# Eight gather slots per loop trip, with window-relative destinations and a chunk-wide iota in place of the node-wide one

A Trainium2 kernel in raw Bass, reviewed for correctness before it was run.

## The reference

~~~python
import numpy as np
import jax
import jax.numpy as jnp
def _softmax(x, axis=-1):
    return jax.nn.softmax(x, axis=axis)
def _gelu(x):
    return jax.nn.gelu(x, approximate=True)
def _silu(x):
    return jax.nn.silu(x)
def _sigmoid(x):
    return jax.nn.sigmoid(x)
def _layernorm(x, axis=-1, eps=1e-05):
    m = jnp.mean(x, axis=axis, keepdims=True)
    v = jnp.var(x, axis=axis, keepdims=True)
    return (x - m) / jnp.sqrt(v + eps)
def _scatter_add(tgt, idx, src, axis=0):
    return tgt.at[idx].add(src)
def _segment_sum(src, seg, n):
    return jax.ops.segment_sum(src, seg, n)
kernel_name = 'mk_gnn_resnorm_d2_gnn_r8_f2a292'
def setup_inputs(seed: int=0):
    np.random.seed(seed)
    _w = jnp.asarray
    def _rec_inputs():
        import jax
        import jax.numpy as jnp
        _gk = jax.random.key(seed)
        x = -0.000202 + 1 * jax.random.normal(jax.random.fold_in(_gk, 1), (6250, 128), jnp.float32)
        src = jax.random.randint(jax.random.fold_in(_gk, 2), (200000,), 0, 6250, jnp.int32)
        dst = jax.random.randint(jax.random.fold_in(_gk, 3), (200000,), 0, 6250, jnp.int32)
        _o = jnp.argsort(dst, stable=True)
        src = src[_o]
        dst = dst[_o]
        edge_attr_16 = 0.000254156 + 0.999948 * jax.random.normal(jax.random.fold_in(_gk, 12), (200000, 16), jnp.float32)
        return (x, src, dst, edge_attr_16)
    x, src, dst, edge_attr_16 = _rec_inputs()
    def _L0_gnn_setup():
        import jax, jax.numpy as jnp
        import numpy as np
        N_NODES = 6250
        N_EDGES = 100000
        HIDDEN = 128
        EDGE_FEAT = 16
        N_LAYERS = 3
        key = jax.random.key(seed)
        ks = jax.random.split(key, 8)
        s1 = 1.0 / np.sqrt(HIDDEN + EDGE_FEAT)
        s2 = 1.0 / np.sqrt(HIDDEN)
        return {'x': jax.random.normal(ks[0], (N_NODES, HIDDEN), jnp.float32), 'edge_index': jax.random.randint(ks[1], (2, N_EDGES), 0, N_NODES, jnp.int32), 'edge_attr': jax.random.normal(ks[2], (N_EDGES, EDGE_FEAT), jnp.float32), 'W1': jax.random.normal(ks[3], (N_LAYERS, HIDDEN + EDGE_FEAT, HIDDEN), jnp.float32) * s1, 'b1': jnp.zeros((N_LAYERS, HIDDEN), jnp.float32), 'W2': jax.random.normal(ks[4], (N_LAYERS, HIDDEN, HIDDEN), jnp.float32) * s2, 'b2': jnp.zeros((N_LAYERS, HIDDEN), jnp.float32), 'Wself': jax.random.normal(ks[5], (N_LAYERS, HIDDEN, HIDDEN), jnp.float32) * s2, 'bself': jnp.zeros((N_LAYERS, HIDDEN), jnp.float32)}
    _L0_gnn_all = _L0_gnn_setup()
    _L0_gnn_in = {k: v for k, v in _L0_gnn_all.items() if k in ('W1', 'b1', 'W2', 'b2', 'Wself', 'bself')}
    del _L0_gnn_all
    def _L1_gnn_setup():
        import jax, jax.numpy as jnp
        import numpy as np
        N_NODES = 6250
        N_EDGES = 100000
        DIM = 128
        key = jax.random.key(seed)
        ks = jax.random.split(key, 8)
        scale = 1.0 / np.sqrt(DIM)
        z = jax.random.normal(ks[0], (N_NODES, DIM), dtype=jnp.float32)
        Wq = jax.random.normal(ks[1], (DIM, DIM), dtype=jnp.float32) * scale
        Wk = jax.random.normal(ks[2], (DIM, DIM), dtype=jnp.float32) * scale
        Wv = jax.random.normal(ks[3], (DIM, DIM), dtype=jnp.float32) * scale
        bq = jnp.zeros((DIM,), dtype=jnp.float32)
        bk = jnp.zeros((DIM,), dtype=jnp.float32)
        bv = jnp.zeros((DIM,), dtype=jnp.float32)
        src = jax.random.randint(ks[4], (N_EDGES,), 0, N_NODES, dtype=jnp.int32)
        dst = jax.random.randint(ks[5], (N_EDGES,), 0, N_NODES, dtype=jnp.int32)
        return {'z': z, 'Wq': Wq, 'bq': bq, 'Wk': Wk, 'bk': bk, 'Wv': Wv, 'bv': bv, 'src': src, 'dst': dst}
    _L1_gnn_all = _L1_gnn_setup()
    _L1_gnn_in = {k: v for k, v in _L1_gnn_all.items() if k in ('Wq', 'bq', 'Wk', 'bk', 'Wv', 'bv')}
    del _L1_gnn_all
    return {'x': x, 'src': src, 'dst': dst, 'edge_attr_16': edge_attr_16, 'L0_gnn_W1': _L0_gnn_in['W1'], 'L0_gnn_b1': _L0_gnn_in['b1'], 'L0_gnn_W2': _L0_gnn_in['W2'], 'L0_gnn_b2': _L0_gnn_in['b2'], 'L0_gnn_Wself': _L0_gnn_in['Wself'], 'L0_gnn_bself': _L0_gnn_in['bself'], 'L1_gnn_Wq': _L1_gnn_in['Wq'], 'L1_gnn_bq': _L1_gnn_in['bq'], 'L1_gnn_Wk': _L1_gnn_in['Wk'], 'L1_gnn_bk': _L1_gnn_in['bk'], 'L1_gnn_Wv': _L1_gnn_in['Wv'], 'L1_gnn_bv': _L1_gnn_in['bv']}
def reference(x, src, dst, edge_attr_16, L0_gnn_W1, L0_gnn_b1, L0_gnn_W2, L0_gnn_b2, L0_gnn_Wself, L0_gnn_bself, L1_gnn_Wq, L1_gnn_bq, L1_gnn_Wk, L1_gnn_bk, L1_gnn_Wv, L1_gnn_bv):
    import jax
    import jax.numpy as jnp
    def _L0_gnn_ref(x, edge_index, edge_attr, W1, b1, W2, b2, Wself, bself):
        import jax, jax.numpy as jnp
        import numpy as np
        N_NODES = 6250
        N_EDGES = 100000
        HIDDEN = 128
        EDGE_FEAT = 16
        N_LAYERS = 3
        src = edge_index[0]
        dst = edge_index[1]
        n = x.shape[0]
        ones = jnp.ones((src.shape[0], 1), x.dtype)
        cnt = jax.ops.segment_sum(ones, dst, num_segments=n)
        denom = jnp.maximum(cnt, 1.0)
        for l in range(W1.shape[0]):
            msg_in = jnp.concatenate([x[src], edge_attr], axis=1)
            h = jax.nn.relu(msg_in @ W1[l] + b1[l]) @ W2[l] + b2[l]
            aggr = jax.ops.segment_sum(h, dst, num_segments=n) / denom
            x = x @ Wself[l] + bself[l] + aggr
        return x
    def _L1_gnn_ref(z, Wq, bq, Wk, bk, Wv, bv, src, dst):
        import jax, jax.numpy as jnp
        import numpy as np
        N_NODES = 6250
        N_EDGES = 100000
        DIM = 128
        tau = 1.0 / np.sqrt(z.shape[-1] * 1.0)
        n = z.shape[0]
        q = z @ Wq + bq
        k = z @ Wk + bk
        v = z @ Wv + bv
        e = jnp.einsum('ed,ed->e', k[src], q[dst]) * jnp.asarray(tau, z.dtype)
        m = jax.ops.segment_max(e, dst, num_segments=n)
        m = jnp.where(jnp.isfinite(m), m, jnp.zeros_like(m))
        ex = jnp.exp(e - m[dst])
        denom = jax.ops.segment_sum(ex, dst, num_segments=n)
        num = jax.ops.segment_sum(ex[:, None] * v[src], dst, num_segments=n)
        h = num / jnp.where(denom > 0, denom, jnp.ones_like(denom))[:, None]
        return h
    edge_index = jnp.stack([src, dst])
    x = _layernorm(x + _L0_gnn_ref(x, edge_index, edge_attr_16, L0_gnn_W1, L0_gnn_b1, L0_gnn_W2, L0_gnn_b2, L0_gnn_Wself, L0_gnn_bself), axis=-1)
    x = _layernorm(x + _L1_gnn_ref(x, L1_gnn_Wq, L1_gnn_bq, L1_gnn_Wk, L1_gnn_bk, L1_gnn_Wv, L1_gnn_bv, src, dst), axis=-1)
    return x
_drawn_inputs = setup_inputs
def setup_inputs(seed=0):
    import zlib
    import numpy as np
    out = dict(_drawn_inputs(seed))
    spreads = {'L0_gnn_b1': (0.0, 0.1),
     'L0_gnn_b2': (0.0, 0.1),
     'L0_gnn_bself': (0.0, 0.1),
     'L1_gnn_bq': (0.0, 0.563),
     'L1_gnn_bk': (0.0, 0.8),
     'L1_gnn_bv': (0.0, 0.1)}
    factors = {}
    for name, (base, spread) in spreads.items():
        noise = np.random.default_rng([zlib.crc32(name.encode()), seed]).standard_normal(out[name].shape)
        drawn = base * np.exp(spread * noise) if base else spread * noise
        out[name] = jnp.asarray(drawn.astype(out[name].dtype))
    for name, factor in factors.items():
        out[name] = (out[name] * factor).astype(out[name].dtype)
    return out
~~~

## The kernel before

This version passed the check below.

Parts that the change does not touch are left out, as marked.

~~~python
from contextlib import ExitStack
import concourse.bass as bass
from concourse import mybir
P = 128
N_NODES, N_EDGES, D, DE, N_LAYERS = 6250, 200000, 128, 16, 3
TILES = 4
GROUP = P * TILES
SLOTS = 4
ROWS = 98
ROUNDS = 4
GROUPS = ROWS * ROUNDS
WIN = 32
CHUNK = 512
CHUNKS = 13
NODES = CHUNK * CHUNKS
NTILES = -(-N_NODES // P)
LAST_ROWS = N_NODES - (NTILES - 1) * P
KV = D + 3 * D // 2
PAD_DST = N_NODES
EPS = 1e-5
TAU = float(D) ** -0.5
MASKED = -1e30
NO_MAX = -1e20
# ... lines 24 to 26 left out
ALU = mybir.AluOpType
ACT = mybir.ActivationFunctionType
AX = mybir.AxisListType
def gnn_attention(nc, x, src, dst, edge_attr, W1, b1, W2, b2, Wself, bself, Wq, bq, Wk, bk, Wv, bv, out):
    ctx = ExitStack()
    with ctx:
        def sb(name, shape, dt=fp32):
            return ctx.enter_context(nc.sbuf_tensor(name, shape, dt))
        def ps(name, shape, dt=fp32):
            return ctx.enter_context(nc.psum_tensor(name, shape, dt))
        def sem(name):
            return ctx.enter_context(nc.semaphore(name))
        gather_rows = nc.dram_tensor("gather_rows", (NODES, D), fp32, kind="Internal").ap()
        kv_rows = nc.dram_tensor("kv_rows", (NODES, KV), fp32, kind="Internal").ap()
        z_rows = nc.dram_tensor("z_rows", (NODES, D), fp32, kind="Internal").ap()
        base_dram = nc.dram_tensor("base_dram", (ROUNDS, ROWS), i32, kind="Internal").ap()
        nodeT = sb("nodeT", [P, NODES])
        acc = sb("acc", [P, 2, NODES])
        maxB = sb("maxB", [P, NODES])
        iotaN = sb("iotaN", [P, NODES])
        dstT = sb("dstT", [P, GROUPS, TILES])
        srcT = sb("srcT", [P, GROUPS, TILES], i32)
        base_row = sb("base_row", [1, GROUPS + 2], i32)
        ident = sb("ident", [P, P])
        ones = sb("ones", [P, P])
        ones_h = sb("ones_h", [P, P], bf16)
        w1x = sb("w1x", [P, D])
        w1e = sb("w1e", [TILES * DE, TILES, D])
        w2 = sb("w2", [P, D])
        wself = sb("wself", [P, D])
        b1_row = sb("b1_row", [1, D])
        b2_row = sb("b2_row", [1, D])
# ... lines 59 to 89 left out
        ind = sb("ind", [P, CHUNK])
        x_stage = sb("x_stage", [P, CHUNK])
        group_den = sb("group_den", [P, WIN])
        tau_bq = sb("tau_bq", [P, 1])
        rows_out = sb("rows_out", [P, TILES, D])
        z_out = sb("z_out", [P, D])
        zT = sb("zT", [P, P])
        stats = sb("stats", [P, 6])
        mv = sb("mv", [P, 2])
        std = sb("std", [P, 1])
        rstd = sb("rstd", [P, 1])
        base_i = sb("base_i", [ROWS, ROUNDS], i32)
        eps_col = sb("eps_col", [P, 1])
        far_dst = sb("far_dst", [P, GROUPS, TILES])
        far_i = sb("far_i", [1, 1], i32)
        is_far = work[:, 0:GROUPS * TILES].rearrange("p (g j) -> p g j", g=GROUPS)
        base_all = work[:, GROUPS * TILES:GROUPS * TILES + GROUPS]
        base_all_i = work[:, GROUPS * TILES + GROUPS:GROUPS * TILES + 2 * GROUPS].bitcast(i32)
        wide = work[:, TILES * CHUNK:2 * TILES * CHUNK].rearrange("p (j w) -> p j w", j=TILES)
        zero_col = sb("zero_col", [P, 1])
        psA = ps("psA", [P, 512])
        psB = ps("psB", [P, 512])
        psC = ps("psC", [P, 512])
        psD = ps("psD", [P, 512])
        psE = ps("psE", [P, 512])
        psF = ps("psF", [P, 512])
        psG = ps("psG", [P, 512])
        psH = ps("psH", [P, 512])
# ... lines 118 to 166 left out
        s_x_in = sem("s_x_in")
        s_x_ps = sem("s_x_ps")
        s_x_sb = sem("s_x_sb")
        s_xs = sem("s_xs")
        s_z = sem("s_z")
        s_zT = sem("s_zT")
        s_zT_ps = sem("s_zT_ps")
        s_z_in = sem("s_z_in")
        s_z_st = sem("s_z_st")
        s_tau_bq = sem("s_tau_bq")
        s_outside, s_gmax, s_prob0, s_prob_rest, s_prob1, s_terms = [sem(n) for n in ("s_outside", "s_gmax", "s_prob0", "s_prob_rest", "s_prob1", "s_terms")]
        f_attr = sem("f_attr")
        f_attrT = sem("f_attrT")
        f_attrT_sb = sem("f_attrT_sb")
        f_gather = sem("f_gather")
        f_idx = sem("f_idx")
        f_onehot = sem("f_onehot")
        f_pre = sem("f_pre")
        f_relu = sem("f_relu")
        f_scatter = sem("f_scatter")
        f_term = sem("f_term")
        h_chain = sem("h_chain")
        h_diag = sem("h_diag")
        h_gather = sem("h_gather")
        h_idx = sem("h_idx")
# ... lines 192 to 219 left out
        FULL = N_EDGES // GROUP - 3 * ROWS
        REST = N_EDGES % GROUP
        with nc.Block() as block:
            @block.sync
            def _(sp):
                for n, table in enumerate((dst, src)):
# ... lines 226 to 229 left out
                    for r in range(ROUNDS - 1):
                        sp.dma_start(natural_i[:, r, :], table[r * ROWS * GROUP:(r + 1) * ROWS * GROUP]
                                     .rearrange("(p e) -> p e", e=GROUP)).then_inc(s_load, 16)
                    o = (ROUNDS - 1) * ROWS * GROUP
                    sp.dma_start(natural_i[0:FULL, 3, :], table[o:o + FULL * GROUP].rearrange("(p e) -> p e", e=GROUP)).then_inc(s_load, 16)
                    sp.dma_start(natural_i[FULL:FULL + 1, 3, 0:REST], table[o + FULL * GROUP:N_EDGES].rearrange("(p e) -> p e", p=1)).then_inc(s_load, 16)
                sp.wait_ge(s_nat, 3)
                with nc.allow_non_contiguous_dma(reason="392 numbers, once"):
# ... lines 238 to 246 left out
                act.dma_start(bkv_row[:, 0:D], bk.rearrange("(a f) -> a f", a=1)).then_inc(s_w, 16)
                act.dma_start(bkv_row[:, D:2 * D], bv.rearrange("(a f) -> a f", a=1)).then_inc(s_w, 16)
                act.dma_start(bq_col[:, :], bq.rearrange("(p a) -> p a", a=1)).then_inc(s_w, 16)
                act.wait_ge(s_w, 96)
            @block.gpsimd
            def _(pool):
                pool.memset(ident[:, :], 0.0).then_inc(s_const, 1)
                pool.memset(ones[:, :], 1.0)
                pool.memset(ones_h[:, :], 1.0)
                pool.wait_ge(s_const, 1)
                pool.affine_select(out=ident[:, :], in_=ident[:, :], compare_op=ALU.not_equal, fill=1.0, base=0,
                                   pattern=[[-1, P]], channel_multiplier=1).then_inc(s_const, 1)
                pool.iota(iotaN[:, :], pattern=[[1, NODES]], base=0, channel_multiplier=0,
                          allow_small_or_imprecise_dtypes=True).then_inc(s_const, 1)
                pool.memset(w1e[:, :, :], 0.0)
                pool.memset(attr[:, :, :], 0.0).then_inc(s_const, 1)
            @block.vector
            def _(dve):
                dve.sem_inc(s_slot_free, SLOTS)
                dve.sem_inc(f_scatter, 1)
                dve.sem_inc(h_mix, 1)
                nc.vector.memset(base_row[:, GROUPS:GROUPS + 2], 0)
                nc.vector.memset(eps_col[:, :], EPS)
                nc.vector.memset(zero_col[:, :], 0.0)
                nc.vector.memset(nodeT[:, :], 0.0)
                nc.vector.memset(acc[:, :, :], 0.0)
                nc.vector.memset(natural_i[:, 3, :], PAD_DST).then_inc(s_nat, 1)
# ... lines 274 to 291 left out
            def _(pe):
                pe.wait_ge(s_const, 2)
                for n in range(2):
                    pe.wait_ge(s_nat, 6 if n else 2)
                    for t in range(16):
                        r, j = t // 4, t % 4
                        if 16 * n + t >= 2:
                            pe.wait_ge(s_tc, 16 * n + t - 1)
                        nc.tensor.transpose(psX[t % 2][:, 0:ROWS], natural[:, r, j:GROUP:TILES], ident[0:ROWS, 0:ROWS]).then_inc(s_tp, 1)
        s_base, s_far_chain, s_far = sem("s_base"), sem("s_far_chain"), sem("s_far")
        with nc.Block() as block:
            @block.sync
            def _(sp):
                sp.dma_start(base_all_i[:, :], base_dram.rearrange("(a r) p -> a (r p)", a=1).to_broadcast([P, GROUPS])).then_inc(s_base, 16)
            @block.vector
            def _(dve):
                chain = Chain(dve, s_far_chain, 0)
                dve.wait_ge(s_base, 16)
                chain.link(nc.vector.tensor_copy(base_all[:, :], base_all_i[:, :]))
                chain.link(nc.vector.tensor_tensor(far_dst[:, :, :], dstT[:, :, :], base_all[:, :].unsqueeze(2).to_broadcast([P, GROUPS, TILES]), ALU.subtract))
                chain.link(nc.vector.tensor_scalar(is_far, far_dst[:, :, :], float(WIN), None, ALU.is_ge))
                chain.link(nc.vector.scalar_tensor_tensor(far_dst[:, :, :], dstT[:, :, :], 1.0, is_far, ALU.add, ALU.mult))
                chain.link(nc.vector.tensor_scalar(far_dst[:, :, :], far_dst[:, :, :], -1.0, None, ALU.add))
                chain.link(nc.vector.tensor_reduce(gmax[:, :], far_dst[:, :, :].rearrange("p g j -> p (g j)"), AX.X, ALU.max))
                chain.link(nc.vector.tensor_scalar(diag[:, :], ident[:, :], gmax[:, :], None, ALU.mult))
                dve.wait_ge(s_far, 1)
                chain.link(nc.vector.tensor_reduce(gmax[0:1, :], psA[0:1, 0:P], AX.X, ALU.max))
                chain.link(nc.vector.tensor_scalar(gmax[0:1, :], gmax[0:1, :], 0.0, None, ALU.is_ge))
                chain.link(nc.vector.tensor_copy(far_i[:, :], gmax[0:1, :]))
            @block.tensor
            def _(pe):
                pe.wait_ge(s_far_chain, 7)
                nc.tensor.matmul(psA[:, 0:P], ones[:, :], diag[:, :], start=True, stop=True).then_inc(s_far, 1)
        far = nc.values_load(far_i[0:1, 0:1], min_val=0, max_val=1)
        s_wl = sem("s_wl")
        with nc.Block() as block:
            @block.sync
            def _(sp):
                sp.dma_start(w1x[:, :], W1[0, 0:D, :]).then_inc(s_wl, 16)
                sp.dma_start(b1_row[:, :], b1[0:1, :]).then_inc(s_wl, 16)
                s = seq("x_in")
                def load(t, rows):
                    sp.wait_ge(seq("xT_ps"), t)
                    sp.dma_start(rows_in[0:rows, 0, :], x[bass.ds(t * P, rows), :]).then_inc(s, 16)
# ... lines 336 to 340 left out
            def _(pe):
                pe.wait_ge(s_wl, 32)
                def tile(t, rows):
# ... lines 344 to 346 left out
                    nc.tensor.matmul(psB[0:rows, 0:D], stage[:, 0:rows], w1x[:, :], start=True, stop=False)
                    nc.tensor.matmul(psB[0:rows, 0:D], ones[0:1, 0:rows], b1_row[:, :], start=False, stop=True).then_inc(seq("row0_ps"), 1)
                with pe.Fori(0, NTILES - 1) as t:
                    tile(t, P)
# ... lines 351 to 372 left out
        ITERS = GROUPS // SLOTS
        with nc.Fori(0, N_LAYERS) as layer:
            with nc.Block() as block:
                @block.sync
                def _(sp):
                    for j in range(TILES):
                        sp.dma_start(w1e[DE * j:DE * (j + 1), j, :], W1[bass.ds(layer, 1), D:D + DE, :].rearrange("a k f -> (a k) f")).then_inc(s_layer_w, 16)
                    def load(g, u, start, edges=GROUP):
                        sp.wait_ge(s_slot_free, layer * GROUPS + g + 1)
                        sp.dma_start(attr[0:edges // TILES, u, :],
                                     edge_attr[bass.ds(start, edges), :].rearrange("(p j) k -> p (j k)", j=TILES)).then_inc(s_attr[u], 16)
                    with sp.Fori(0, ITERS - 1) as it:
                        for u in range(SLOTS):
                            load(it * SLOTS + u, u, (it * SLOTS + u) * GROUP)
                    g = GROUPS - SLOTS
                    load(g, 0, g * GROUP)
                    load(g + 1, 1, (g + 1) * GROUP)
                    load(g + 2, 2, (g + 2) * GROUP, REST)
                    load(g + 3, 3, N_EDGES - GROUP)
                    hold(sp, s_layer_w, (layer + 1) * 64)
                @block.gpsimd
                def _(pool):
                    with pool.Fori(0, ITERS) as it:
                        for u in range(SLOTS):
                            hold(pool, s_idx, layer * GROUPS + it * SLOTS + u + 1)
                            for j in range(TILES):
                                nc.gpsimd.indirect_dma_start(msg[:, u, j, :], None, gather_rows[0:N_NODES, :],
                                                             bass.IndirectOffsetOnAxis(ap=idx[u][:, j:j + 1], axis=0)).then_inc(s_gather[u], 16)
                @block.scalar
                def _(act):
                    def copy_idx(g, u):
# ... lines 404 to 431 left out
                def _(pe):
# ... lines 433 to 435 left out
                    def edge_term(g, u):
                        pe.wait_ge(s_attrT_sb, layer * GROUPS + g + 1)
                        nc.tensor.matmul((psA, psB)[u % 2][:, :], attrT[:, u, :], w1e[:, :, :].rearrange("p j f -> p (j f)"),
                                         start=True, stop=True).then_inc(s_edge_term, 1)
                    def scatter(g, u):
                        n = layer * GROUPS + g + 1
# ... lines 442 to 469 left out
                def _(dve):
# ... lines 471 to 474 left out
                    def third_part(g, u):
                        dve.wait_ge(s_part1, layer * GROUPS + g + 1)
                        nc.vector.tensor_tensor(parts[:, u % 2, 2, :, :], msg[:, u, :, :], parts[:, u % 2, 1, :, :], ALU.subtract).then_inc(s_parts, 1)
                    def accumulate(g, u, base):
                        dve.wait_ge(s_scatter, layer * GROUPS + g + 1)
                        a = acc[:, :, bass.ds(base, WIN)]
                        nc.vector.tensor_tensor(a, a, (psE, psF)[u % 2][:, 0:2 * WIN].rearrange("p (c w) -> p c w", c=2), ALU.add).then_inc(s_slot_free, 1)
                    def step(it, u, base, base_before, first=False):
                        g = it * SLOTS + u
                        before = (u - 1) % SLOTS
                        m = msg[:, u, :, :].rearrange("p j f -> p (j f)")
                        dve.wait_ge(s_gather[u], (layer * ITERS + it + 1) * 64)
                        dve.wait_ge(s_edge_term, layer * GROUPS + g + 1)
                        nc.vector.tensor_tensor(m, (psA, psB)[u % 2][:, :], m, ALU.add).then_inc(s_pre, 1)
                        if not first:
                            third_part(g - 1, before)
                        nc.vector.tensor_tensor(onehot[:, u % 2, :, :],
                                                iotaN[:, bass.ds(base, WIN)].unsqueeze(1).to_broadcast([P, TILES, WIN]),
                                                dstT[:, bass.ds(g, 1), :].rearrange("p a j -> p j a").to_broadcast([P, TILES, WIN]),
                                                ALU.is_equal).then_inc(s_onehot, 1)
                        dve.wait_ge(s_part0, layer * GROUPS + g + 1)
                        nc.vector.scalar_tensor_tensor(m, m, 0.0, parts[:, u % 2, 0, :, :].rearrange("p j f -> p (j f)"), ALU.max, ALU.subtract).then_inc(s_rest, 1)
                        if not first:
                            accumulate(g - 1, before, base_before)
                    bases = load_bases(0, SLOTS)
                    for u in range(SLOTS):
                        step(0, u, bases[u], bases[u - 1], first=(u == 0))
                    with dve.Fori(1, ITERS) as it:
                        bases = load_bases(it * SLOTS - 1, SLOTS + 1)
                        for u in range(SLOTS):
# ... lines 505 to 508 left out
            with nc.If(far > 0):
                with nc.Block() as block:
                    @block.sync
                    def _(sp):
                        def load(n, start, edges=GROUP):
                            sp.wait_ge(f_scatter, (layer * GROUPS + n) * CHUNKS + 1)
                            sp.dma_start(attr[0:edges // TILES, 0, :], edge_attr[bass.ds(start, edges), :].rearrange("(p j) k -> p (j k)", j=TILES)).then_inc(f_attr, 16)
                        with sp.Fori(0, GROUPS - 2) as g:
# ... lines 517 to 519 left out
                    @block.gpsimd
                    def _(pool):
                        with pool.Fori(0, GROUPS) as g:
                            hold(pool, f_idx, layer * GROUPS + g + 1)
# ... lines 524 to 537 left out
                    def _(pe):
                        with pe.Fori(0, GROUPS) as g:
# ... lines 540 to 542 left out
                            pe.wait_ge(f_attrT_sb, n)
                            nc.tensor.matmul(psA[:, :], attrT[:, 0, :], w1e[:, :, :].rearrange("p j f -> p (j f)"), start=True, stop=True).then_inc(f_term, 1)
                            hold(pe, f_relu, n)
                            with pe.Fori(0, CHUNKS) as c:
                                hold(pe, f_onehot, (n - 1) * CHUNKS + c + 1)
                                for j in range(TILES):
                                    nc.tensor.matmul(psE[:, :], msg[:, 0, j, :], wide[:, j, :], start=(j == 0), stop=(j == TILES - 1))
                                for j in range(TILES):
                                    last = nc.tensor.matmul(psF[:, :], ones[:, :], wide[:, j, :], start=(j == 0), stop=(j == TILES - 1))
                                last.then_inc(f_scatter, 1)
                    @block.vector
                    def _(dve):
                        with dve.Fori(0, GROUPS) as g:
                            n = layer * GROUPS + g + 1
                            dve.wait_ge(f_gather, n * 64)
                            dve.wait_ge(f_term, n)
                            m = msg[:, 0, :, :].rearrange("p j f -> p (j f)")
                            nc.vector.tensor_tensor(m, psA[:, :], m, ALU.add).then_inc(f_pre, 1)
                            with dve.Fori(0, CHUNKS) as c:
                                nc.vector.tensor_tensor(wide[:, :, :],
                                                        iotaN[:, bass.ds(c * CHUNK, CHUNK)].unsqueeze(1).to_broadcast([P, TILES, CHUNK]),
                                                        far_dst[:, bass.ds(g, 1), :].rearrange("p a j -> p j a").to_broadcast([P, TILES, CHUNK]),
                                                        ALU.is_equal).then_inc(f_onehot, 1)
                                hold(dve, f_scatter, (n - 1) * CHUNKS + c + 2)
                                a0, a1 = acc[:, 0, bass.ds(c * CHUNK, CHUNK)], acc[:, 1, bass.ds(c * CHUNK, CHUNK)]
                                nc.vector.tensor_tensor(a0, a0, psE[:, :], ALU.add)
                                nc.vector.tensor_tensor(a1, a1, psF[:, :], ALU.add)
            with nc.Block() as block:
                @block.sync
                def _(sp):
                    sp.dma_start(w2[:, :], W2[bass.ds(layer, 1), :, :].rearrange("a k f -> (a k) f")).then_inc(s_nw, 16)
                    sp.dma_start(wself[:, :], Wself[bass.ds(layer, 1), :, :].rearrange("a k f -> (a k) f")).then_inc(s_nw, 16)
                    sp.dma_start(b2_row[:, :], b2[bass.ds(layer, 1), :]).then_inc(s_nw, 16)
                    sp.dma_start(bself_col[:, :], bself[bass.ds(layer, 1), :].rearrange("a (p b) -> (a p) b", b=1)).then_inc(s_nw, 16)
                    nxt = (layer + 1) % N_LAYERS
# ... lines 578 to 580 left out
                    with sp.Fori(0, CHUNKS) as c:
                        sp.wait_ge(s_rows_sb, layer * CHUNKS + c + 1)
                        sp.dma_start(gather_rows[bass.ds(c * CHUNK, CHUNK), :].rearrange("(s p) f -> p s f", p=P), rows_out[:, :, :]).then_inc(s_rows_st, 16)
                    hold(sp, s_rows_st, (layer + 1) * CHUNKS * 16)
                @block.vector
                def _(dve):
                    with dve.Fori(0, CHUNKS) as c:
# ... lines 588 to 592 left out
                        nc.vector.tensor_tensor(ind[:, :], count, stage2[:, :], ALU.mult)
                        nc.vector.tensor_tensor(stage[:, :], total, stage2[:, :], ALU.mult).then_inc(s_mean, 1)
                        dve.wait_ge(s_rows_ps, n)
                        nc.vector.tensor_copy(rows_out[:, :, :], psB[:, :].rearrange("p (s f) -> p s f", s=TILES)).then_inc(s_rows_sb, 1)
# ... lines 597 to 599 left out
                def _(pe):
                    hold(pe, s_nw, (layer + 1) * 96)
                    with pe.Fori(0, CHUNKS) as c:
# ... lines 603 to 605 left out
                        nc.tensor.matmul(psA[:, :], b2_row[:, :], ind[0:1, :], start=False, stop=False)
                        nc.tensor.matmul(psA[:, :], wself[:, :], nodeT[:, bass.ds(c * CHUNK, CHUNK)], start=False, stop=True).then_inc(s_x_ps, 1)
                        pe.wait_ge(s_x_sb, n)
                        for s in range(TILES):
# ... lines 610 to 619 left out
        def layernorm(dve, chain, n, y, result, signal):
# ... lines 621 to 623 left out
            chain.link(nc.vector.reciprocal(rstd[:, :], std[:, :]))
            nc.vector.tensor_scalar(result, y, mv[:, 0:1], rstd[:, :], ALU.subtract, ALU.mult).then_inc(signal, 1)
        def root(act, n):
            act.wait_ge(s_var, n)
            nc.scalar.activation(std[:, :], mv[:, 1:2], ACT.Sqrt, bias=eps_col[:, :]).then_inc(s_std, 1)
        with nc.Block() as block:
# ... lines 630 to 654 left out
            def _(pe):
                with pe.Fori(0, NTILES) as t:
# ... lines 657 to 660 left out
                    pe.wait_ge(s_zT, t + 1)
                    nc.tensor.matmul(psD[:, 0:P], wq[:, :], zT[:, :], start=True, stop=True).then_inc(s_q_ps, 1)
                    nc.tensor.matmul(psB[:, 0:2 * D], zT[:, :], wkv[:, :], start=True, stop=False)
                    nc.tensor.matmul(psB[:, 0:2 * D], ones[0:1, :], bkv_row[:, :], start=False, stop=True).then_inc(s_kv_ps, 1)
            @block.vector
            def _(dve):
                nc.vector.memset(maxB[:, :], NO_MAX)
                with dve.Fori(0, NTILES) as t:
# ... lines 669 to 678 left out
                    chain.link(nc.vector.tensor_copy(v[:, 1, :], rows_out[:, 0, :]))
                    nc.vector.tensor_tensor(v[:, 2, :], rows_out[:, 0, :], v[:, 1, :], ALU.subtract).then_inc(s_kv_sb, 1)
                    dve.wait_ge(s_kv_st, (t + 1) * 16)
                    hold(dve, s_z_st, (t + 1) * 16)
        with nc.Block() as block:
            @block.gpsimd
            def _(pool):
                with pool.Fori(0, ITERS) as it:
                    for u in range(SLOTS):
# ... lines 688 to 728 left out
            def _(pe):
# ... lines 730 to 733 left out
                def keys(g, u, it):
                    hold(pe, s_gather[u], (N_LAYERS * ITERS + it + 1) * 64)
                    for j in range(TILES):
                        last = nc.tensor.transpose((psA, psG)[j // 2][:, (j % 2) * P:(j % 2 + 1) * P], kv[:, u, j, 0:D], ident[:, :])
                        if j % 2:
                            last.then_inc(s_keysT_ps, 1)
                def scores(g, base):
                    for j in range(TILES):
                        if j % 2 == 0:
# ... lines 743 to 748 left out
                def spread_max(g):
                    hold(pe, s_diag, g + 1)
                    nc.tensor.matmul(psD[:, 0:P], ones[:, :], diag[:, :], start=True, stop=True).then_inc(s_maxB_ps, 1)
                def mix(g, u):
                    v = kv[:, u, :, D:KV].bitcast(bf16)
# ... lines 754 to 781 left out
                        step(it, u, bases[u + 1], last=SLOTS + 2)
                bases = load_bases(GROUPS - SLOTS)
                for u in range(SLOTS):
                    step(ITERS - 1, u, bases[u + 1])
            @block.vector
            def _(dve):
                regs = [nc.vector.alloc_register(f"abase{u}") for u in range(SLOTS + 2)]
                def load_bases(first):
                    nc.vector.load(regs, base_row[0:1, bass.ds(first, SLOTS + 2)])
                    return [nc.vector.snap(r, min_val=0, max_val=PAD_DST) for r in regs]
                def find_outside(g, u, base):
                    nc.vector.tensor_tensor(outside[:, u % 2, :, :],
                                            iotaN[:, bass.ds(base, WIN)].unsqueeze(1).to_broadcast([P, TILES, WIN]),
                                            dstT[:, bass.ds(g, 1), :].rearrange("p a j -> p j a").to_broadcast([P, TILES, WIN]),
                                            ALU.not_equal).then_inc(s_outside, 1)
                def mask(g, u):
                    dve.wait_ge(s_outside, g + 1)
                    dve.wait_ge(s_score_ps, g + 1)
                    nc.vector.scalar_tensor_tensor(score[:, u % 2, :, :].rearrange("p j w -> p (j w)"), outside[:, u % 2, :, :].rearrange("p j w -> p (j w)"),
                                                   MASKED, psB[:, 0:P], ALU.mult, ALU.add).then_inc(s_masked, 1)
                def group_maxima(g):
                    dve.wait_ge(s_scoreT, g + 1)
                    nc.vector.reduce_max(gmax[:, :], psC[:, 0:P], AX.X).then_inc(s_gmax, 1)
                    dve.wait_ge(s_gmax, g + 1)
                    nc.vector.tensor_scalar(diag[:, :], ident[:, :], gmax[:, :], None, ALU.mult).then_inc(s_diag, 1)
                def shift(g, u, base, chain):
                    win = maxB[:, bass.ds(base, WIN)]
                    dve.wait_ge(s_maxB_ps, g + 1)
                    chain.link(nc.vector.reduce_max(group_max[:, :], psD[:, 0:P].rearrange("p (j w) -> p w j", j=TILES), AX.X))
                    chain.link(nc.vector.tensor_tensor(new_max[:, :], group_max[:, :], win, ALU.max))
                    nc.vector.tensor_tensor(decay[:, u % 2, :], win, new_max[:, :], ALU.subtract)
                    nc.vector.tensor_tensor(score[:, u % 2, :, :], score[:, u % 2, :, :], new_max[:, :].unsqueeze(1).to_broadcast([P, TILES, WIN]), ALU.subtract).then_inc(s_shifted, 1)
                def split(g, u):
                    dve.wait_ge(s_prob0, g + 1)
                    nc.vector.tensor_tensor(score[:, u % 2, :, :], score[:, u % 2, :, :], probs[:, u % 2, 0, :, :], ALU.subtract).then_inc(s_prob_rest, 1)
                    dve.wait_ge(s_prob1, g + 1)
                    nc.vector.tensor_tensor(probs[:, u % 2, 2, :, :], score[:, u % 2, :, :], probs[:, u % 2, 1, :, :], ALU.subtract).then_inc(s_terms, 1)
                def accumulate(g, u, base, chain):
                    dve.wait_ge(s_mix, g + 1)
                    a, a0, a1 = acc[:, :, bass.ds(base, WIN)], acc[:, 0, bass.ds(base, WIN)], acc[:, 1, bass.ds(base, WIN)]
# ... lines 822 to 824 left out
                    nc.vector.tensor_tensor(a1, a1, group_den[:, :], ALU.add)
                    nc.vector.tensor_tensor(a0, a0, psE[:, 0:WIN], ALU.add).then_inc(s_slot_free, 1)
                def step(it, u, bases, last=SLOTS):
                    g = it * SLOTS + u
# ... lines 829 to 850 left out
        with nc.If(far > 0):
            with nc.Block() as block:
                @block.sync
                def _(sp):
                    sp.wait_ge(h_mix, GROUPS * TILES * CHUNKS + 1)
                @block.gpsimd
                def _(pool):
                    with pool.Fori(0, GROUPS) as g:
                        hold(pool, h_idx, g + 1)
# ... lines 860 to 863 left out
                def _(act):
                    with act.Fori(0, GROUPS) as g:
# ... lines 866 to 869 left out
                        for j in range(TILES):
                            with act.Fori(0, CHUNKS) as c:
                                act.wait_ge(h_shifted, (g * TILES + j) * CHUNKS + c + 1)
                                nc.scalar.activation(wide[:, 2, :], wide[:, 2, :], ACT.Exp)
                                nc.scalar.activation(wide[:, 0, :], wide[:, 0, :], ACT.Exp).then_inc(h_probs, 1)
                @block.tensor
                def _(pe):
                    with pe.Fori(0, GROUPS) as g:
# ... lines 878 to 882 left out
                        for j in range(TILES):
                            with pe.Fori(0, CHUNKS) as c:
                                m = (g * TILES + j) * CHUNKS + c + 1
                                nc.tensor.matmul(psB[:, :], keysT[:, j * P:(j + 1) * P], nodeT[:, bass.ds(c * CHUNK, CHUNK)], start=True, stop=True).then_inc(h_score, 1)
                                hold(pe, h_masked, m)
                                for b in range(TILES):
                                    last = nc.tensor.transpose(psC[:, b * P:(b + 1) * P], wide[:, 0, b * P:(b + 1) * P], ident[:, :])
                                last.then_inc(h_scoreT, 1)
                                hold(pe, h_diag, m)
                                nc.tensor.matmul(psD[:, :], ones[:, :], stage[:, :], start=True, stop=True).then_inc(h_max, 1)
                                hold(pe, h_probs, m)
                                nc.tensor.matmul(psE[:, :], rows_out[:, j, :], wide[:, 0, :], start=True, stop=True)
                                nc.tensor.matmul(psF[:, :], ones[:, :], wide[:, 0, :], start=True, stop=True).then_inc(h_mix, 1)
                @block.vector
                def _(dve):
                    with dve.Fori(0, GROUPS) as g:
                        dve.wait_ge(h_gather, (g + 1) * 64)
                        v = kv[:, 0, :, D:KV].bitcast(bf16)
                        link = Chain(dve, h_value, g * 2)
                        link.link(nc.vector.tensor_tensor(rows_out[:, :, :], v[:, :, D:2 * D], v[:, :, 2 * D:3 * D], ALU.add))
                        link.link(nc.vector.tensor_tensor(rows_out[:, :, :], rows_out[:, :, :], v[:, :, 0:D], ALU.add), held=True)
                        for j in range(TILES):
                            with dve.Fori(0, CHUNKS) as c:
                                m = (g * TILES + j) * CHUNKS + c + 1
                                chain = Chain(dve, h_chain, (m - 1) * 4)
                                chain.link(nc.vector.tensor_tensor(wide[:, 1, :], iotaN[:, bass.ds(c * CHUNK, CHUNK)],
                                                                   far_dst[:, bass.ds(g, 1), j].to_broadcast([P, CHUNK]), ALU.not_equal))
                                dve.wait_ge(h_score, m)
                                nc.vector.scalar_tensor_tensor(wide[:, 0, :], wide[:, 1, :], MASKED, psB[:, :], ALU.mult, ALU.add).then_inc(h_masked, 1)
                                dve.wait_ge(h_scoreT, m)
                                chain.link(nc.vector.reduce_max(gmax4[:, :], psC[:, :].rearrange("p (b e) -> p b e", b=TILES), AX.X))
                                nc.vector.tensor_tensor(stage[:, :].rearrange("p (b w) -> p b w", b=TILES), ident[:, :].unsqueeze(1).to_broadcast([P, TILES, P]),
                                                        gmax4[:, :].unsqueeze(2).to_broadcast([P, TILES, P]), ALU.mult).then_inc(h_diag, 1)
                                dve.wait_ge(h_max, m)
                                win = maxB[:, bass.ds(c * CHUNK, CHUNK)]
                                chain.link(nc.vector.tensor_tensor(wide[:, 3, :], psD[:, :], win, ALU.max))
                                nc.vector.tensor_tensor(wide[:, 2, :], win, wide[:, 3, :], ALU.subtract)
                                nc.vector.tensor_tensor(wide[:, 0, :], wide[:, 0, :], wide[:, 3, :], ALU.subtract).then_inc(h_shifted, 1)
                                dve.wait_ge(h_mix, m + 1)
                                a = acc[:, :, bass.ds(c * CHUNK, CHUNK)]
                                nc.vector.tensor_tensor(a, a, wide[:, 2, :].unsqueeze(1).to_broadcast([P, 2, CHUNK]), ALU.mult)
                                chain.link(nc.vector.tensor_copy(win, wide[:, 3, :]))
# ... lines 925 to 927 left out
        with nc.Block() as block:
# ... lines 929 to 948 left out
            def _(dve):
                with dve.Fori(0, NTILES) as t:
# ... lines 951 to 953 left out
                    chain.link(nc.vector.reciprocal(stage2[:, 0:P], stage2[:, 0:P]))
                    nc.vector.tensor_tensor(stage[:, 0:P], acc[:, 0, bass.ds(t * P, P)], stage2[:, 0:P], ALU.mult).then_inc(s_h, 1)
                    dve.wait_ge(s_z_in, (t + 1) * 16)
                    dve.wait_ge(s_hT, t + 1)
# ... lines 958 to 960 left out
def kernel(**inputs):
# ... lines 962 to 969 left out
    for name in names:
        a = _np.ascontiguousarray(inputs[name])
        arrays[f"in_{name}"] = a
        args.append(nc.dram_tensor(f"in_{name}", a.shape, _mybir.dt.from_np(a.dtype), kind="ExternalInput").ap())
    out = nc.dram_tensor("out", (N_NODES, D), _mybir.dt.float32, kind="ExternalOutput").ap()
# ... lines 975 to 978 left out
~~~

## The change

The change doubles the slots of the edge pipeline from four to eight, so that attribute loads and row gathers can run further ahead of compute. It pays for the space by replacing the `[P, NODES]` iota with one of `CHUNK` columns and a small table of chunk starts. Destinations are rebased once to the base of their group, so the window one-hot compares `dstT` with `iota[:, 0:WIN]`. The rare wide path subtracts the chunk start into `rel` before its compare.

~~~diff
--- before.py
+++ after.py
@@ -4,9 +4,9 @@
 P = 128
 N_NODES, N_EDGES, D, DE, N_LAYERS = 6250, 200000, 128, 16, 3
 TILES = 4
 GROUP = P * TILES
-SLOTS = 4
+SLOTS = 8
 ROWS = 98
 ROUNDS = 4
 GROUPS = ROWS * ROUNDS
 WIN = 32
@@ -42,9 +42,10 @@
         base_dram = nc.dram_tensor("base_dram", (ROUNDS, ROWS), i32, kind="Internal").ap()
         nodeT = sb("nodeT", [P, NODES])
         acc = sb("acc", [P, 2, NODES])
         maxB = sb("maxB", [P, NODES])
-        iotaN = sb("iotaN", [P, NODES])
+        iota = sb("iota", [P, CHUNK])
+        chunk_start = sb("chunk_start", [P, CHUNKS])
         dstT = sb("dstT", [P, GROUPS, TILES])
         srcT = sb("srcT", [P, GROUPS, TILES], i32)
         base_row = sb("base_row", [1, GROUPS + 2], i32)
         ident = sb("ident", [P, P])
@@ -101,8 +102,9 @@
         base_i = sb("base_i", [ROWS, ROUNDS], i32)
         eps_col = sb("eps_col", [P, 1])
         far_dst = sb("far_dst", [P, GROUPS, TILES])
         far_i = sb("far_i", [1, 1], i32)
+        rel = sb("rel", [P, TILES])
         is_far = work[:, 0:GROUPS * TILES].rearrange("p (g j) -> p g j", g=GROUPS)
         base_all = work[:, GROUPS * TILES:GROUPS * TILES + GROUPS]
         base_all_i = work[:, GROUPS * TILES + GROUPS:GROUPS * TILES + 2 * GROUPS].bitcast(i32)
         wide = work[:, TILES * CHUNK:2 * TILES * CHUNK].rearrange("p (j w) -> p j w", j=TILES)
@@ -175,8 +177,9 @@
         s_z_st = sem("s_z_st")
         s_tau_bq = sem("s_tau_bq")
         s_outside, s_gmax, s_prob0, s_prob_rest, s_prob1, s_terms = [sem(n) for n in ("s_outside", "s_gmax", "s_prob0", "s_prob_rest", "s_prob1", "s_terms")]
         f_attr = sem("f_attr")
+        f_rel = sem("f_rel")
         f_attrT = sem("f_attrT")
         f_attrT_sb = sem("f_attrT_sb")
         f_gather = sem("f_gather")
         f_idx = sem("f_idx")
@@ -255,10 +258,12 @@
                 pool.memset(ones_h[:, :], 1.0)
                 pool.wait_ge(s_const, 1)
                 pool.affine_select(out=ident[:, :], in_=ident[:, :], compare_op=ALU.not_equal, fill=1.0, base=0,
                                    pattern=[[-1, P]], channel_multiplier=1).then_inc(s_const, 1)
-                pool.iota(iotaN[:, :], pattern=[[1, NODES]], base=0, channel_multiplier=0,
+                pool.iota(iota[:, :], pattern=[[1, CHUNK]], base=0, channel_multiplier=0,
                           allow_small_or_imprecise_dtypes=True).then_inc(s_const, 1)
+                pool.iota(chunk_start[:, :], pattern=[[CHUNK, CHUNKS]], base=0, channel_multiplier=0,
+                          allow_small_or_imprecise_dtypes=True)
                 pool.memset(w1e[:, :, :], 0.0)
                 pool.memset(attr[:, :, :], 0.0).then_inc(s_const, 1)
             @block.vector
             def _(dve):
@@ -307,11 +312,13 @@
             def _(dve):
                 chain = Chain(dve, s_far_chain, 0)
                 dve.wait_ge(s_base, 16)
                 chain.link(nc.vector.tensor_copy(base_all[:, :], base_all_i[:, :]))
-                chain.link(nc.vector.tensor_tensor(far_dst[:, :, :], dstT[:, :, :], base_all[:, :].unsqueeze(2).to_broadcast([P, GROUPS, TILES]), ALU.subtract))
-                chain.link(nc.vector.tensor_scalar(is_far, far_dst[:, :, :], float(WIN), None, ALU.is_ge))
-                chain.link(nc.vector.scalar_tensor_tensor(far_dst[:, :, :], dstT[:, :, :], 1.0, is_far, ALU.add, ALU.mult))
+                each_base = base_all[:, :].unsqueeze(2).to_broadcast([P, GROUPS, TILES])
+                nc.vector.tensor_scalar(far_dst[:, :, :], dstT[:, :, :], 1.0, None, ALU.add)
+                chain.link(nc.vector.tensor_tensor(is_far, dstT[:, :, :], each_base, ALU.subtract))
+                chain.link(nc.vector.tensor_copy(dstT[:, :, :], is_far))
+                chain.link(nc.vector.scalar_tensor_tensor(far_dst[:, :, :], dstT[:, :, :], float(WIN), far_dst[:, :, :], ALU.is_ge, ALU.mult))
                 chain.link(nc.vector.tensor_scalar(far_dst[:, :, :], far_dst[:, :, :], -1.0, None, ALU.add))
                 chain.link(nc.vector.tensor_reduce(gmax[:, :], far_dst[:, :, :].rearrange("p g j -> p (g j)"), AX.X, ALU.max))
                 chain.link(nc.vector.tensor_scalar(diag[:, :], ident[:, :], gmax[:, :], None, ALU.mult))
                 dve.wait_ge(s_far, 1)
@@ -383,13 +390,12 @@
                                      edge_attr[bass.ds(start, edges), :].rearrange("(p j) k -> p (j k)", j=TILES)).then_inc(s_attr[u], 16)
                     with sp.Fori(0, ITERS - 1) as it:
                         for u in range(SLOTS):
                             load(it * SLOTS + u, u, (it * SLOTS + u) * GROUP)
-                    g = GROUPS - SLOTS
-                    load(g, 0, g * GROUP)
-                    load(g + 1, 1, (g + 1) * GROUP)
-                    load(g + 2, 2, (g + 2) * GROUP, REST)
-                    load(g + 3, 3, N_EDGES - GROUP)
+                    for u in range(SLOTS - 2):
+                        load(GROUPS - SLOTS + u, u, (GROUPS - SLOTS + u) * GROUP)
+                    load(GROUPS - 2, SLOTS - 2, (GROUPS - 2) * GROUP, REST)
+                    load(GROUPS - 1, SLOTS - 1, N_EDGES - GROUP)
                     hold(sp, s_layer_w, (layer + 1) * 64)
                 @block.gpsimd
                 def _(pool):
                     with pool.Fori(0, ITERS) as it:
@@ -488,9 +494,9 @@
                         nc.vector.tensor_tensor(m, (psA, psB)[u % 2][:, :], m, ALU.add).then_inc(s_pre, 1)
                         if not first:
                             third_part(g - 1, before)
                         nc.vector.tensor_tensor(onehot[:, u % 2, :, :],
-                                                iotaN[:, bass.ds(base, WIN)].unsqueeze(1).to_broadcast([P, TILES, WIN]),
+                                                iota[:, 0:WIN].unsqueeze(1).to_broadcast([P, TILES, WIN]),
                                                 dstT[:, bass.ds(g, 1), :].rearrange("p a j -> p j a").to_broadcast([P, TILES, WIN]),
                                                 ALU.is_equal).then_inc(s_onehot, 1)
                         dve.wait_ge(s_part0, layer * GROUPS + g + 1)
                         nc.vector.scalar_tensor_tensor(m, m, 0.0, parts[:, u % 2, 0, :, :].rearrange("p j f -> p (j f)"), ALU.max, ALU.subtract).then_inc(s_rest, 1)
@@ -558,12 +564,13 @@
                             dve.wait_ge(f_term, n)
                             m = msg[:, 0, :, :].rearrange("p j f -> p (j f)")
                             nc.vector.tensor_tensor(m, psA[:, :], m, ALU.add).then_inc(f_pre, 1)
                             with dve.Fori(0, CHUNKS) as c:
-                                nc.vector.tensor_tensor(wide[:, :, :],
-                                                        iotaN[:, bass.ds(c * CHUNK, CHUNK)].unsqueeze(1).to_broadcast([P, TILES, CHUNK]),
-                                                        far_dst[:, bass.ds(g, 1), :].rearrange("p a j -> p j a").to_broadcast([P, TILES, CHUNK]),
-                                                        ALU.is_equal).then_inc(f_onehot, 1)
+                                link = Chain(dve, f_rel, (n - 1) * CHUNKS + c)
+                                link.link(nc.vector.tensor_tensor(rel[:, :], far_dst[:, bass.ds(g, 1), :].rearrange("p a j -> p (a j)"),
+                                                                  chunk_start[:, bass.ds(c, 1)].to_broadcast([P, TILES]), ALU.subtract))
+                                nc.vector.tensor_tensor(wide[:, :, :], iota[:, :].unsqueeze(1).to_broadcast([P, TILES, CHUNK]),
+                                                        rel[:, :].unsqueeze(2).to_broadcast([P, TILES, CHUNK]), ALU.is_equal).then_inc(f_onehot, 1)
                                 hold(dve, f_scatter, (n - 1) * CHUNKS + c + 2)
                                 a0, a1 = acc[:, 0, bass.ds(c * CHUNK, CHUNK)], acc[:, 1, bass.ds(c * CHUNK, CHUNK)]
                                 nc.vector.tensor_tensor(a0, a0, psE[:, :], ALU.add)
                                 nc.vector.tensor_tensor(a1, a1, psF[:, :], ALU.add)
@@ -790,9 +797,9 @@
                     nc.vector.load(regs, base_row[0:1, bass.ds(first, SLOTS + 2)])
                     return [nc.vector.snap(r, min_val=0, max_val=PAD_DST) for r in regs]
                 def find_outside(g, u, base):
                     nc.vector.tensor_tensor(outside[:, u % 2, :, :],
-                                            iotaN[:, bass.ds(base, WIN)].unsqueeze(1).to_broadcast([P, TILES, WIN]),
+                                            iota[:, 0:WIN].unsqueeze(1).to_broadcast([P, TILES, WIN]),
                                             dstT[:, bass.ds(g, 1), :].rearrange("p a j -> p j a").to_broadcast([P, TILES, WIN]),
                                             ALU.not_equal).then_inc(s_outside, 1)
                 def mask(g, u):
                     dve.wait_ge(s_outside, g + 1)
@@ -903,11 +910,11 @@
                         link.link(nc.vector.tensor_tensor(rows_out[:, :, :], rows_out[:, :, :], v[:, :, 0:D], ALU.add), held=True)
                         for j in range(TILES):
                             with dve.Fori(0, CHUNKS) as c:
                                 m = (g * TILES + j) * CHUNKS + c + 1
-                                chain = Chain(dve, h_chain, (m - 1) * 4)
-                                chain.link(nc.vector.tensor_tensor(wide[:, 1, :], iotaN[:, bass.ds(c * CHUNK, CHUNK)],
-                                                                   far_dst[:, bass.ds(g, 1), j].to_broadcast([P, CHUNK]), ALU.not_equal))
+                                chain = Chain(dve, h_chain, (m - 1) * 5)
+                                chain.link(nc.vector.tensor_tensor(rel[:, 0:1], far_dst[:, bass.ds(g, 1), j], chunk_start[:, bass.ds(c, 1)], ALU.subtract))
+                                chain.link(nc.vector.tensor_tensor(wide[:, 1, :], iota[:, :], rel[:, 0:1].to_broadcast([P, CHUNK]), ALU.not_equal))
                                 dve.wait_ge(h_score, m)
                                 nc.vector.scalar_tensor_tensor(wide[:, 0, :], wide[:, 1, :], MASKED, psB[:, :], ALU.mult, ALU.add).then_inc(h_masked, 1)
                                 dve.wait_ge(h_scoreT, m)
                                 chain.link(nc.vector.reduce_max(gmax4[:, :], psC[:, :].rearrange("p (b e) -> p b e", b=TILES), AX.X))
~~~

## The check

The check is the build for the chip, then a run in the instruction-level simulator with its race detector on. The run must end, and the outputs must be finite and agree with the reference within bounds. The ways it can end:

A. it passes
B. a data race: two accesses to the same memory (SBUF, PSUM or DRAM) that nothing orders, a PSUM bank conflict among them
C. a semaphore race: a wait that different increments can meet, or an increment or clear that is not ordered with a wait and can change what the wait sees
D. deadlock or hang: instructions wait on each other for ever, whether the build finds the cycle, the simulator stops, or the run times out
E. NaN or inf turns up in an output or on the way
F. wrong values: finite, but they differ from the reference by more than the check allows
G. a read of memory that was never written or still holds another tile's data, or an access out of bounds
H. the build refuses the kernel: no space, an operand or instruction that the hardware rules do not allow, or a check of the builder such as low-precision accumulation
I. the chip stops the program with an error

## The review, before the run

**Rebasing `dstT`.** The chain begins with `base_all`. An unlinked `tensor_scalar(far_dst, dstT, 1.0, ...)` then runs before the linked subtract into `is_far`.
- `tensor_copy(dstT, is_far)` overwrites what the unlinked op read, and the later `scalar_tensor_tensor` reads what it wrote. Both follow a wait on an increment of a later instruction on the same in-order engine. The passing version already relies on this pattern: `ind` is unlinked before the `s_mean` increment.
- The links are copy 1, subtract 2, copy 3, compare-multiply 4, minus one 5, reduce 6 and diag 7. `pe.wait_ge(s_far_chain, 7)` therefore still matches.
- `is_far` covers `work` 0:1568, `base_all` 1568:1960 and `base_all_i` 1960:2352, so they are disjoint.
- The values are `(rel >= 32) * (dst + 1) - 1`, as before, and all are small integers exact in fp32.
- Both visible window users, the one-hot and `find_outside`, now use `iota[:, 0:WIN]`. The wide path uses `far_dst`, which stays absolute.
- `acc` and `maxB` are still addressed by `base`.

**Iota setup.** `chunk_start` gets no increment of its own. It precedes the signalled `attr` memset on the same engine, exactly as `w1e` already did, and its readers are in later blocks. Values 0 to 6144 in steps of 512 are exact.

**Slots.** 392 / 8 = 49 trips with no remainder.
- `s_slot_free` starts at 8. `load` of group 8 waits for 9, which is the first accumulate, so slot 0 is free.
- In layer 1, group 0 waits for 393, below the 400 reached after layer 0.
- The tail loads groups 384 to 389 in full. Group 390 loads 320 edges from 199680, ending at 200000. Group 391 reloads the last 512 edges.
- The partial load leaves 48 partitions of slot 6 with older finite data. Those edges have the padding destination.
- `s_gather[u]` gets 64 per trip, matching `(layer * ITERS + it + 1) * 64`.

**Buffers indexed by `u % 2`.** Eight is even, so the parity carries across trips. Step g writes `onehot` after step g-1 ran `accumulate(g - 2)`, which waited on `s_scatter`. This does not depend on the slot count. `pre(g)` follows that accumulate as well, and the waits that guard `parts` should follow from it.

**Base row.** The last attention load starts at 384 and reads 10 entries, ending at 394 = `GROUPS + 2`. The last two were zeroed. The layer loop ends at 383 + 9 = 392.

**Wide path.** The edges are sorted with about 32 per node. A group of 512 spans about 16 nodes, so `far` should be 0 and this code is only built.
- `f_rel` takes one link per trip, which fits its base `(n - 1) * CHUNKS + c`.
- The attention chain now links `rel`, `wide[:, 1]`, `gmax4`, `wide[:, 3]` and the copy to `win`, five in all, matching `(m - 1) * 5`.
- `[P, 1]` slices broadcast to `[P, TILES]` and `[P, CHUNK]` have legal shapes.
- `wide` now lies over higher `msg` slots if `msg` is a view of `work`, but this path touches only slot 0.

**Space.** Removing `iotaN` frees 26624 bytes per partition. `iota`, `chunk_start` and `rel` take 2116 back.
- Four more slots cost 20480 bytes for `kv`, about 1024 for `attr`, 2048 for `attrT` and 64 for the indices, about 23616.
- The net is about 890 bytes less, provided `msg` shares `work` with `kv`. The placement of `wide` beyond slot 0 suggests that it does.
- The Trainium skill's SBUF page gives about 208 KiB usable per partition. A rough total comes close to that, so a separate `msg` (another 8 KiB) could overflow.

**Least trusted.** The build resources come first: SBUF size, and the DVE and PE registers. `SLOTS + 2` now means 10 registers per base load, each snapped, where it was 6. The allocator's limit is not visible. Next come left-out lines that might confuse `SLOTS` with `TILES`, which were equal before. Every visible use keeps them apart.

A 68%, B 5%, C 3%, D 4%, E 1%, F 4%, G 2%, H 12%, I 1%

Forecast: A.

## The result

The version passed the check.

## Which parts matter

Each of these was run through the same check:

- the change without its part at lines 8 to 8 (from `SLOTS = 4`) of the kernel before: passed the check

## Why

The version passed, and the run with `SLOTS = 4` kept passed too. So the iota and rebasing rework passes at either slot count. The reverse, eight slots with the old `iotaN`, was not run, so no run shows that the saved space was needed.

**Window compare.** The old test was `dst == base + w`, read from `iotaN[:, bass.ds(base, WIN)]`. The new one is `dst - base == w`, read from `iota[:, 0:WIN]`. They are the same test as long as `base_all` holds the same base per group as the `base` that addresses `acc` and `maxB`. All values are small integers, exact in fp32. Both visible window readers, the one-hot and `find_outside`, were changed together. One left on the absolute `iotaN`, had that tensor been kept, would have matched wrong columns or none wherever the base is not 0, giving wrong values.

**Rebasing in place.** `tensor_copy(dstT[:, :, :], is_far)` destroys the absolute destinations, so `far_dst` must take `dst + 1` first. The `tensor_scalar` that does so stands ahead of it, with the linked subtract between them. Had it stood after the copy, `far_dst` would have held relative numbers and the wide path, when taken, would have scattered to wrong nodes.

**Chain counts.** The linked steps up to `diag` are still seven: copy, subtract, copy, compare-multiply, minus one, reduce, diag. `pe.wait_ge(s_far_chain, 7)` therefore still means that `diag` is written. Linking the new `tensor_scalar` as well would have made `diag` the eighth link, and the matmul could have read it too early.

**Trip counts.** `ITERS` is 392 // 8 = 49 with no remainder. A slot count of 16 would have left eight groups out of the loops. `s_slot_free` begins at 8, and `load` of group 8 waits for 9, the first `accumulate`. Each trip adds four times 16 to `s_gather[u]`, matching `(layer * ITERS + it + 1) * 64`.

**Tail loads.** They are now placed by `SLOTS - 2` and `SLOTS - 1`. With four slots they give slots 0 to 3 as before; with eight they give groups 384 to 391. Leaving the four old calls would have given the two special loads to groups 386 and 387 and loaded nothing for groups 388 to 391, so waits for those on `s_attr[4]` to `s_attr[7]` could not be met.

**Double buffers and bases.** Eight is even, so `u % 2` still alternates from the last slot of a trip to slot 0 of the next. The attention read of ten bases from 384 ends at 394 = `GROUPS + 2`, the size of `base_row`, whatever the slot count.

**Not settled.** About 32 edges per node, sorted, make a group span about 16 nodes, so `far` is very probably 0. Then the bodies under `nc.If(far > 0)` were built but not run. Their new counts, one link per trip for `f_rel` and five for `h_chain`, hold by reading only. Any overlap of `wide` with higher slots in `work` is then likewise untested. The margin left in SBUF is not shown, only that the build accepted it.

## On a chip

With eight slots more row gathers may be outstanding on the Pool queue, and the Trainium skill's page on debugging hangs names too many descriptors for the SBUF carveout on that queue as a cause of hangs; nothing shown tells how close this kernel comes. The bodies under `nc.If(far > 0)` also remain open on a chip for data that sets `far`, which rests on the code alone.

## The review in hindsight

The forecast was right. The deciding steps were counts: seven links against `pe.wait_ge(s_far_chain, 7)`, 49 whole trips, 64 per trip on `s_gather[u]`, and parity kept because eight is even. The review also judged that the wide path would only be built.

One flaw is real. The 12% for H rested on registers and on space, and for space on "A rough total comes close to that", with no sum written out; only the difference of about 890 bytes was worked, and that hung on `msg` sharing `work`.

A smaller gap is "Those edges have the padding destination", which stops before the rebasing. The padding value becomes 6250 minus the base, and if it matches it lands in column 6250 of `acc`, past the last real node, so the old attributes in slot 6 still do no harm.

## What to carry to other kernels

When a slot count changes, recount everything that was written for the old number: the remainder of groups over slots, tail slots, the initial credit of the free semaphore, waits per trip, and the parity of buffers indexed by slot modulo two. When a table is rebased in place, find every reader and make sure that anything needing the old values copies them first. When steps are added to or removed from a counted chain, recount the links against each fixed wait and each base multiplier. A pass says little about a branch that the test data very probably never takes.
